# A change to a kernel

A Trainium2 kernel in raw Bass. Each change is traced through the code before it is run; then its result is given, and at the end why.

## The inputs

From the reference program:

~~~python
kernel_name = 'mk_prb_d1_jaxref_r8_2d1c0c'
~~~

The reference program's inputs, by name, type and shape:

~~~text
L0_attn_x: float32 [32, 256, 128]
L0_attn_wq: float32 [16, 128, 8]
L0_attn_bq: float32 [16, 1, 8]
L0_attn_wk: float32 [16, 128, 8]
L0_attn_bk: float32 [16, 1, 8]
L0_attn_wv: float32 [16, 128, 8]
L0_attn_bv: float32 [16, 1, 8]
L0_attn_wo: float32 [128, 128]
L0_attn_bo: float32 [128]
L0_ffn_W_r: float32 [128, 128]
L0_ffn_W_k: float32 [128, 128]
L0_ffn_W_v: float32 [128, 128]
L0_ffn_mu_r: float32 [128]
L0_ffn_mu_k: float32 [128]
~~~

## The kernel

This version passes the check below. Lines that stand in the diff are not repeated here, as marked.

~~~python
from contextlib import ExitStack
import concourse.bass as bass
from concourse import mybir
F32 = mybir.dt.float32
BF16 = mybir.dt.bfloat16
ALU = mybir.AluOpType
ACT = mybir.ActivationFunctionType
AX_X = mybir.AxisListType.X
P = 128
B, S, D = 32, 256, 128
H = 16
E = D // H
ST = S // P
SCALE = float(E) ** -0.5
EPS = 1e-5
G = 4
NG = H // G
VW = 32
Q_PARTS = "hhhmlm"
K_PARTS = "mlhhhm"
TERMS = len(Q_PARTS)
KS = TERMS * E
RG = P // 2
KZ = P - 3
Q_SLOTS = {"h": (0, 3, 1), "m": (3, 6, 2), "l": (4, 5, 1)}
K_SLOTS = {"h": (2, 5, 1), "m": (0, 6, 5), "l": (1, 2, 1)}
HALF = H // 2
PR = HALF // 2
W_Q, W_K, W_V, W_O, W_R, W_KK, W_VV = range(7)
C_BQ, C_BK, C_BV, C_MUR, C_MUK = range(5)
T_FIRST, T_LAST = -3, B
LOOP = (2, 14)
def rows_of(u):
    return u // HALF, (u % HALF) // 2, u % 2
def split_attention_ffn_kernel(nc, x, weights, columns, bo, out):
    assert all(Q_PARTS[i] == p for p, s in Q_SLOTS.items() for i in range(*s))
    assert all(K_PARTS[i] == p for p, s in K_SLOTS.items() for i in range(*s))
    spill = nc.dram_tensor("spill", [2, 2, TERMS, P, S], BF16, kind="Internal").ap()
    with ExitStack() as ctx:
        def sb(name, shape, dt=F32):
            return ctx.enter_context(nc.sbuf_tensor(name, shape, dt))
        def psum(name, shape, dt=F32):
            return ctx.enter_context(nc.psum_tensor(name, shape, dt))
        def sem(name):
            return ctx.enter_context(nc.semaphore(name))
        w = sb("w", [P, 7, D])
        col = sb("col", [P, 5])
        bo_all = sb("bo_all", [P, D])
        ident = sb("ident", [P, P])
        ident16 = sb("ident16", [P, P], BF16)
        x_in = [sb(f"x_in{i}", [P, ST, D]) for i in range(2)]
        stats = sb("stats", [P, ST, 6])
        moments = sb("moments", [P, ST, 2])
        var_eps = sb("var_eps", [P, ST])
        minus_half = sb("minus_half", [P, ST])
        rstd = sb("rstd", [P, ST])
        xn = sb("xn", [P, ST, D])
        xn_t = [sb(f"xn_t{i}", [P, 1 + S]) for i in range(2)]
        qk = sb("qk", [P, 2, S])
        qk_h = sb("qk_h", [P, 2, S], BF16)
        qk_rest = sb("qk_rest", [P, 2, S])
        qk_m = sb("qk_m", [P, 2, S], BF16)
        qk_l = sb("qk_l", [P, 2, S], BF16)
        ops = [sb(f"ops{i}", [P, 2, 3, PR, S], BF16) for i in range(2)]
        neg_max = [sb(f"neg_max{i}", [P, ST, 2, PR]) for i in range(2)]
        max_rest = [sb(f"max_rest{i}", [P, ST, 2, PR]) for i in range(2)]
        zeros = sb("zeros", [P, ST, 2, PR])
        max_parts = [sb(f"max_parts{i}", [P, ST, 2, 3, PR], BF16) for i in range(2)]
        shift = [sb(f"shift{i}", [2 * 3 * PR, S], BF16) for i in range(2)]
        probs = [sb(f"probs{i}", [P, G, ST, S]) for i in range(2)]
        val = [sb(f"val{i}", [P, ST, H, VW]) for i in range(2)]
        mixed = [sb(f"mixed{i}", [P, G // 2, S]) for i in range(2)]
        inv_den = sb("inv_den", [P, 2, ST, 2 * G])
        att = sb("att", [P, ST, 2, 2 * G, E])
        att_t = sb("att_t", [P, S])
        dx = sb("dx", [P, S])
        mixed_x = [sb(f"mixed_x{i}", [P, 2, S]) for i in range(2)]
        gate = sb("gate", [P, ST * D])
# ... lines 79 to 85 stand in the diff
        bank_exp = [psum(f"bank_exp{i}", [P, ST, S]) for i in range(2)]
        bank_val = [psum(f"bank_val{i}", [P, 2, S]) for i in range(2)]
# ... lines 88 to 93 stand in the diff
        xn_done, xn_t_psum, xn_t_done = sem("xn_done"), sem("xn_t_psum"), sem("xn_t_done")
        qk_psum, qk_done = sem("qk_psum"), sem("qk_done")
        h_done, rest1_done, m_done, l_done = sem("h_done"), sem("rest1_done"), sem("m_done"), sem("l_done")
        spill_done = sem("spill_done")
        ops_in = [sem(f"ops_in{i}") for i in range(2)]
        max_scores = [sem(f"max_scores{u}") for u in range(H)]
        max_done = [sem(f"max_done{u}") for u in range(H)]
        max_h = [sem(f"max_h{i}") for i in range(2)]
        max_rest1 = [sem(f"max_rest1_{i}") for i in range(2)]
        max_m = [sem(f"max_m{i}") for i in range(2)]
        max_split = [sem(f"max_split{i}") for i in range(2)]
        shift_psum = [sem(f"shift_psum{i}") for i in range(2)]
        shift_done = [sem(f"shift_done{i}") for i in range(2)]
        shift_in = [sem(f"shift_in{i}") for i in range(2)]
        exp_scores = [sem(f"exp_scores{u}") for u in range(H)]
        exp_done = [sem(f"exp_done{u}") for u in range(H)]
        val_psum, val_done = sem("val_psum"), sem("val_done")
        mix_psum = [sem(f"mix_psum{g}") for g in range(NG)]
        mixed_done = [sem(f"mixed_done{i}") for i in range(2)]
        tokens_psum = [sem(f"tokens_psum{i}") for i in range(2)]
        inv_done = [sem(f"inv_done{i}") for i in range(2)]
        att_done = [sem(f"att_done{i}") for i in range(2)]
        att_t_psum, att_t_done, wo_psum = sem("att_t_psum"), sem("att_t_done"), sem("wo_psum")
        dx_done, mu_dx_done, mix_tokens_done = sem("dx_done"), sem("mu_dx_done"), sem("mix_tokens_done")
        gate_psum, act_r_done, gate_done = sem("gate_psum"), sem("act_r_done"), sem("gate_done")
        act_sq_done, ffn_psum, ffn_done = sem("act_sq_done"), sem("ffn_psum"), sem("ffn_done")
        x_bo_done, rest_done, y_done = sem("x_bo_done"), sem("rest_done"), sem("y_done")
        out_done = [sem(f"out_done{i}") for i in range(2)]
        N_WEIGHT_DMAS = 3
        def after(eng, semaphore, count):
            if not isinstance(count, int) or count > 0:
                eng.wait_ge(semaphore, count)
        def steps(eng, step, transfers=()):
            def straight(t):
                def n(d):
                    return min(t + d + 1, B)
                step(t, t % 2, n, lambda d, m: 16 * m * n(d), lambda d: 16 * min((t + d) // 2 + 1, B // 2),
                     lambda d: 0 <= t + d < B)
            for t in range(T_FIRST, 2 * LOOP[0]):
                straight(t)
            with eng.Fori(*LOOP) as k:
                done = {j: eng.compute_val(k * 2 + (j + 1)) for j in range(-2, 5)}
                transferred = {(j, m): eng.compute_val(k * (32 * m) + 16 * m * (j + 1))
                               for m in transfers for j in range(-1, 4)}
                pair = {j: eng.compute_val(k * 16 + 16 * (j + 1)) for j in range(-2, 3)}
                for c in range(2):
                    step(k * 2 + c, c, lambda d, c=c: done[c + d], lambda d, m, c=c: transferred[c + d, m],
                         lambda d, c=c: pair[(c + d) // 2], lambda d: True)
            for t in range(2 * LOOP[1], T_LAST + 1):
                straight(t)
        x_dram = x.rearrange("b (n p) d -> b p n d", p=P)
        out_dram = out.rearrange("b (n p) d -> b p n d", p=P)
        block = ctx.enter_context(nc.Block())
        @block.sync
        def _(sp):
            def load_x(b, parity):
                return sp.dma_start(x_in[parity][:, :, :], x_dram[b]).then_inc(x_in_done[parity], 16)
            load_x(0, 0)
            sp.dma_start(w[:, :, :], weights).then_inc(weights_in, 16)
            sp.dma_start(col[:, :], columns).then_inc(weights_in, 16)
            sp.dma_start(bo_all[:, :], bo.partition_broadcast(P)).then_inc(weights_in, 16)
            load_x(1, 1)
            def load_ops(half, p, spilled, before):
                after(sp, spill_done, spilled)
                after(sp, ops_in[half], before)
                for r in range(2):
                    src = spill[p].rearrange("a s (e g pr) c -> g (s e) a (pr c)", e=E, pr=PR)[2 * half + r]
                    sp.dma_start(ops[p][RG * r:RG * r + KS, half, r:3:2 - r],
                                 src).then_inc(ops_in[half], 16)
            def load_shift(half, p, count, before):
                after(sp, shift_done[half], count)
                after(sp, shift_in[half], before)
# ... lines 166 to 200 stand in the diff
                    sp.dma_start(out_dram[t - 1], y[1 - p][:, :].rearrange("p (n d) -> p n d", n=ST)).then_inc(
                        out_done[1 - p], 16)
            steps(sp, step, (2, 6))
            for i in range(2):
                sp.wait_ge(out_done[i], 16 * (B // 2))
        @block.gpsimd
        def _(pool):
            nc.gpsimd.memset(ident[:, :], 0.0).then_inc(ident_zero, 1)
            pool.wait_ge(ident_zero, 1)
            nc.gpsimd.affine_select(out=ident[:, :], in_=ident[:, :], compare_op=ALU.not_equal, fill=1.0, base=0,
                                    pattern=[[-1, P]], channel_multiplier=1).then_inc(ident_made, 1)
            pool.wait_ge(weights_in, 16 * N_WEIGHT_DMAS)
            pool.wait_ge(consts_made, 1)
            def split_max(half, count, before):
                m, zero = neg_max[half], zeros[:, :, :, :]
                part = [max_parts[half][:, :, :, j, :] for j in range(3)]
                last_unit = HALF * (half + 1) - 2
                after(pool, max_done[last_unit], count)
                after(pool, shift_psum[half], before)
                nc.gpsimd.tensor_tensor(part[0], m[:, :, :, :], zero, ALU.add).then_inc(max_h[half], 1)
                pool.wait_ge(max_h[half], count)
                nc.gpsimd.tensor_tensor(max_rest[half][:, :, :, :], m[:, :, :, :], part[0],
                                        ALU.subtract).then_inc(max_rest1[half], 1)
                pool.wait_ge(max_rest1[half], count)
                nc.gpsimd.tensor_tensor(part[1], max_rest[half][:, :, :, :], zero, ALU.add).then_inc(max_m[half], 1)
                pool.wait_ge(max_m[half], count)
                nc.gpsimd.tensor_tensor(part[2], max_rest[half][:, :, :, :], part[1],
                                        ALU.subtract).then_inc(max_split[half], 1)
# ... lines 229 to 240 stand in the diff
                    pool.wait_ge(xn_t_done, n(2))
                    after(pool, mu_dx_done, n(1))
                    nc.gpsimd.tensor_tensor(dx[:, :], cur, prev, ALU.subtract).then_inc(dx_done, 1)
                    pool.wait_ge(dx_done, n(2))
                    after(pool, gate_psum, n(0))
                    nc.gpsimd.tensor_tensor(mix[:, :, :], dx[:, :].unsqueeze(1).broadcast_to([P, 2, S]),
                                            col[:, C_MUR:C_MUK + 1].unsqueeze(2).broadcast_to([P, 2, S]),
                                            ALU.mult).then_inc(mu_dx_done, 1)
                    pool.wait_ge(mu_dx_done, n(2))
                    nc.gpsimd.tensor_tensor(mix[:, :, :], mix[:, :, :], prev.unsqueeze(1).broadcast_to([P, 2, S]),
                                            ALU.add).then_inc(mix_tokens_done, 1)
                if live(2):
                    pool.wait_ge(h_done, n(2))
                    after(pool, l_done, n(1))
# ... lines 255 to 260 stand in the diff
                    nc.gpsimd.tensor_tensor(act_sq[:, :], act_r[:, :], act_r[:, :], ALU.mult).then_inc(act_sq_done, 1)
                    split_max(0, n(1), n(0))
                if live(2):
                    pool.wait_ge(m_done, n(2))
# ... lines 265 to 279 stand in the diff
        def _(act):
            act.wait_ge(weights_in, 16 * N_WEIGHT_DMAS)
            act.wait_ge(consts_made, 1)
            def move_mixed(i, count, before):
                act.wait_ge(mix_psum[2 * i + 1], count)
                after(act, tokens_psum[i], before)
                nc.scalar.copy(mixed[i][:, :, :], bank_val[i][:, :, :]).then_inc(mixed_done[i], 1)
            def move_shift(half, count, before):
                act.wait_ge(shift_psum[half], count)
                after(act, shift_in[half], before)
                nc.scalar.copy(shift[half][:, :], misc[1][0:2 * 3 * PR, 0:S // 2].bitcast(BF16)).then_inc(
                    shift_done[half], 1)
            def step(t, p, n, moved, paired, live):
                for u in range(H):
                    if live(0):
                        g = u // G
                        act.wait_ge(exp_scores[u], n(0))
                        if u % G == 0:
# ... lines 298 to 313 stand in the diff
                            after(act, rest1_done, n(1))
                            for a in range(2):
                                last = nc.scalar.activation(qk[:, a, :], misc[0][:, a * S:(a + 1) * S], ACT.Identity,
                                                            bias=col[:, C_BQ + a:C_BQ + a + 1])
                            last.then_inc(qk_done, 1)
                    if u == 6 and live(1):
                        act.wait_ge(gate_psum, n(1))
                        after(act, ffn_done, n(0))
# ... lines 322 to 362 stand in the diff
                nc.vector.reciprocal(inv_den[:, i], den).then_inc(inv_done[i], 1)
            def tokens_scale(i, count, before):
                dve.wait_ge(inv_done[i], count)
                after(dve, att_t_psum, before)
                num = misc[i][:, :].rearrange("p (n k w) -> p n k w", n=ST, w=VW)[:, :, :, 0:E]
                nc.vector.tensor_tensor(att[:, :, i], num,
                                        inv_den[:, i].unsqueeze(3).broadcast_to([P, ST, 2 * G, E]),
# ... lines 370 to 376 stand in the diff
                        hf, pr, r = rows_of(v)
                        dve.wait_ge(max_scores[v], n(1))
                        if u % HALF == 0:
# ... lines 380 to 431 stand in the diff
                        nc.vector.scalar_tensor_tensor(out=ffn[:, :], in0=gate[:, :], scalar=1.0,
                                                       in1=misc[1][:, 0:ST * D], op0=ALU.add,
                                                       op1=ALU.mult).then_inc(ffn_done, 1)
# ... lines 435 to 442 stand in the diff
                    if g == 0:
                        pe.wait_ge(val_done, t_count)
                    if g % 2 == 0:
                        after(pe, mixed_done[g // 2], before)
                for j in range(G):
                    last = nc.tensor.matmul(bank_val[g // 2][VW * j:VW * (j + 1), g % 2, :],
                                            val[parity][:, i, G * g + j, :], probs[g % 2][:, j, i, :],
                                            start=(i == 0), stop=(i == ST - 1))
                if i == ST - 1:
                    last.then_inc(mix_psum[g], 1)
            def tokens(i, count):
                pe.wait_ge(mixed_done[i], count)
                for st in range(ST):
                    for g in range(2):
                        k = st * 2 + g
# ... lines 458 to 465 stand in the diff
                                               max_parts[half][:, st].rearrange("p r j k -> p (r j k)"),
                                               ident16[:, :])
                last.then_inc(shift_psum[half], 1)
            def step(t, p, n, moved, paired, live):
                for u in range(H):
                    v = u ^ 1
                    if live(0):
                        if u % HALF == 0:
                            pe.wait_ge(shift_in[u // HALF], moved(0, 2))
                        after(pe, exp_done[(u - 2) % H], n(0) if u >= 2 else n(-1))
                    if live(1):
                        if u % HALF == 0:
                            pe.wait_ge(ops_in[u // HALF], moved(1, 2))
                        after(pe, max_done[(v - 2) % H], n(1) if v >= 2 else n(0))
                    for i in range(ST):
                        if live(0):
                            hf, pr, r = rows_of(u)
                            q, k = (ops[p][:, hf, slot, pr, :] for slot in (r, 2))
                            last = nc.tensor.matmul(bank_exp[u % 2][:, i, :], k[:, i * P:(i + 1) * P], q,
                                                    start=True, stop=True)
                            if i == ST - 1:
                                last.then_inc(exp_scores[u], 1)
                        if live(1):
                            hf, pr, r = rows_of(v)
                            q, k = (ops[1 - p][0:KZ, hf, slot, pr, :] for slot in (r, 2))
                            last = nc.tensor.matmul(bank_max[v % 2][:, i, :], q[:, i * P:(i + 1) * P], k,
                                                    start=True, stop=True)
                            if i == ST - 1:
# ... lines 494 to 511 stand in the diff
                            nc.tensor.matmul(misc[1][:, i * D:(i + 1) * D], mixed_x[1 - p][:, 0, i * P:(i + 1) * P],
# ... lines 513 to 581 stand in the diff
    import numpy as np
    import concourse.bacc as bacc
    from concourse.bass_utils import run_bass_kernel_spmd
    def by_rows(a):
        return a.reshape(2, PR, 2, -1, E).transpose(3, 4, 0, 2, 1).reshape(-1, D)
    def by_heads(a):
        return a.transpose(1, 0, 2).reshape(-1, D)
    weights = np.stack([by_rows(np.asarray(L0_attn_wq)), by_rows(np.asarray(L0_attn_wk)),
                        by_heads(np.asarray(L0_attn_wv)), np.asarray(L0_attn_wo).T, np.asarray(L0_ffn_W_r).T,
                        np.asarray(L0_ffn_W_k).T, np.asarray(L0_ffn_W_v).T], axis=1)
    columns = np.stack([by_rows(np.asarray(L0_attn_bq))[0], by_rows(np.asarray(L0_attn_bk))[0],
                        by_heads(np.asarray(L0_attn_bv))[0], np.asarray(L0_ffn_mu_r), np.asarray(L0_ffn_mu_k)], axis=1)
    arrays = {"x": np.asarray(L0_attn_x), "weights": weights, "columns": columns, "bo": np.asarray(L0_attn_bo)}
    arrays = {name: np.ascontiguousarray(a) for name, a in arrays.items()}
    nc = bacc.Bacc("TRN2", target_bir_lowering=False, num_devices=1)
    args = [nc.dram_tensor(name, a.shape, mybir.dt.from_np(a.dtype), kind="ExternalInput").ap()
            for name, a in arrays.items()]
    args.append(nc.dram_tensor("y_out", (B, S, D), F32, kind="ExternalOutput").ap())
    split_attention_ffn_kernel(nc, *args)
    r = run_bass_kernel_spmd(nc, [arrays], core_ids=[0])
    return r.results[0]["y_out"]
~~~

## The check

Each version is built for the chip and then run in the instruction-level simulator with its race detector on. The run must end, and the outputs must be finite and agree with the reference within bounds. A version can fail by a data race, a semaphore race, a deadlock, NaN or inf, wrong values, a read of memory that it has not written, or a refusal by the build. The simulator fills memory that was never written with NaN and refuses most reads of bytes that still belong to an earlier tile.

## Change 1, to the kernel above

~~~diff
--- before.py
+++ after.py
@@ -79,7 +79,7 @@
         act_r = sb("act_r", [P, S])
         act_sq = sb("act_sq", [P, S])
         ffn = sb("ffn", [P, ST * D])
-        x_bo = sb("x_bo", [P, ST, D])
+        x_bo = [sb(f"x_bo{i}", [P, ST, D]) for i in range(2)]
         rest = [sb(f"rest{i}", [P, ST * D]) for i in range(2)]
         y = [sb(f"y{i}", [P, ST * D]) for i in range(2)]
         bank_max = [psum(f"bank_max{i}", [P, ST, S]) for i in range(2)]
@@ -88,6 +88,7 @@
         misc = [psum(f"misc{i}", [P, 512]) for i in range(2)]
         weights_in = sem("weights_in")
         ident_zero, ident_made, consts_made = sem("ident_zero"), sem("ident_made"), sem("consts_made")
+        ops_made, val_made = sem("ops_made"), sem("val_made")
         x_in_done = [sem(f"x_in_done{i}") for i in range(2)]
         stats_done, moments_done, var_done, rstd_done = (sem("stats_done"), sem("moments_done"), sem("var_done"),
                                                          sem("rstd_done"))
@@ -166,35 +167,36 @@
                 for r in range(2):
                     sp.dma_start(ops[p][KZ:P, half, r],
                                  shift[half][r * 3 * PR:(r + 1) * 3 * PR, :]).then_inc(shift_in[half], 16)
+            def spill_part(p, part, tile, made, n):
+                sp.wait_ge(made, n(2))
+                for a, slots in enumerate((Q_SLOTS[part], K_SLOTS[part])):
+                    dst = spill[p, a, slots[0]:slots[1]:slots[2]].rearrange("s p c -> p s c")
+                    src = tile[:, a, :].unsqueeze(1).broadcast_to([P, len(range(*slots)), S])
+                    sp.dma_start(dst, src).then_inc(spill_done, 16)
             def step(t, p, n, moved, paired, live):
                 if live(1):
                     after(sp, exp_scores[H - 1], n(-1))
-                    if not live(-1):
-                        sp.wait_ge(consts_made, 1)
                     load_ops(1, 1 - p, moved(1, 6), moved(0, 2))
-                if live(3) and (not isinstance(t, int) or t + 3 >= 2):
-                    after(sp, x_bo_done, n(1))
-                    after(sp, xn_done, n(1))
-                    load_x(t + 3, 1 - p)
                 if live(0):
                     load_shift(1, p, n(0), moved(-1, 2))
                 if live(2):
                     after(sp, ops_in[0], moved(0, 2))
                     after(sp, ops_in[1], moved(0, 2))
                     after(sp, spill_done, moved(1, 6))
-                    for part, tile, made in (("h", qk_h, h_done), ("m", qk_m, m_done), ("l", qk_l, l_done)):
-                        sp.wait_ge(made, n(2))
-                        for a, slots in enumerate((Q_SLOTS[part], K_SLOTS[part])):
-                            count = len(range(*slots))
-                            dst = spill[p, a, slots[0]:slots[1]:slots[2]].rearrange("s p c -> p s c")
-                            src = tile[:, a, :].unsqueeze(1).broadcast_to([P, count, S])
-                            sp.dma_start(dst, src).then_inc(spill_done, 16)
+                    spill_part(p, "h", qk_h, h_done, n)
+                    spill_part(p, "m", qk_m, m_done, n)
                 if live(1):
                     load_shift(0, 1 - p, n(1), moved(0, 2))
                 if live(2):
+                    spill_part(p, "l", qk_l, l_done, n)
+                if live(4) and (not isinstance(t, int) or t + 4 >= 2):
+                    after(sp, x_bo_done, n(2))
+                    after(sp, xn_done, n(2))
+                    load_x(t + 4, p)
+                if live(2):
                     after(sp, exp_scores[HALF - 1], n(0))
                     if not live(0):
-                        sp.wait_ge(consts_made, 1)
+                        sp.wait_ge(ops_made, n(2))
                     load_ops(0, p, moved(2, 6), moved(1, 2))
                 if live(-1):
                     sp.wait_ge(y_done, n(-1))
@@ -229,12 +231,6 @@
             def step(t, p, n, moved, paired, live):
                 if live(0):
                     split_max(1, n(0), n(-1))
-                if live(1):
-                    pool.wait_ge(x_in_done[1 - p], paired(1))
-                    after(pool, rest_done, n(0))
-                    nc.gpsimd.tensor_tensor(x_bo[:, :, :], x_in[1 - p][:, :, :],
-                                            bo_all[:, :].unsqueeze(1).broadcast_to([P, ST, D]),
-                                            ALU.add).then_inc(x_bo_done, 1)
                 if live(2):
                     prev, cur = xn_t[p][:, 0:S], xn_t[p][:, 1:1 + S]
                     mix = mixed_x[p]
@@ -255,6 +251,10 @@
                     after(pool, m_done, n(1))
                     nc.gpsimd.tensor_tensor(qk_rest[:, :, :], qk[:, :, :], qk_h[:, :, :],
                                             ALU.subtract).then_inc(rest1_done, 1)
+                if live(3):
+                    pool.wait_ge(var_done, n(3))
+                    after(pool, xn_done, n(2))
+                    nc.gpsimd.tensor_tensor(rstd[:, :], var_eps[:, :], minus_half[:, :], ALU.pow).then_inc(rstd_done, 1)
                 if live(1):
                     pool.wait_ge(act_r_done, n(1))
                     after(pool, ffn_psum, n(0))
@@ -265,15 +265,17 @@
                     after(pool, spill_done, moved(1, 6))
                     nc.gpsimd.tensor_tensor(qk_l[:, :, :], qk_rest[:, :, :], qk_m[:, :, :],
                                             ALU.subtract).then_inc(l_done, 1)
-                if live(3):
-                    pool.wait_ge(var_done, n(3))
-                    after(pool, xn_done, n(2))
-                    nc.gpsimd.tensor_tensor(rstd[:, :], var_eps[:, :], minus_half[:, :], ALU.pow).then_inc(rstd_done, 1)
+                    pool.wait_ge(x_in_done[p], paired(2))
+                    after(pool, rest_done, n(0))
+                    nc.gpsimd.tensor_tensor(x_bo[p][:, :, :], x_in[p][:, :, :],
+                                            bo_all[:, :].unsqueeze(1).broadcast_to([P, ST, D]),
+                                            ALU.add).then_inc(x_bo_done, 1)
                 if live(1):
                     pool.wait_ge(ffn_done, n(1))
                     after(pool, y_done, n(-1))
                     pool.wait_ge(x_bo_done, n(1))
-                    nc.gpsimd.tensor_tensor(rest[1 - p][:, :], ffn[:, :], x_bo[:, :, :].rearrange("p n d -> p (n d)"),
+                    nc.gpsimd.tensor_tensor(rest[1 - p][:, :], ffn[:, :],
+                                            x_bo[1 - p][:, :, :].rearrange("p n d -> p (n d)"),
                                             ALU.add).then_inc(rest_done, 1)
             steps(pool, step, (6,))
         @block.scalar
@@ -298,16 +300,11 @@
                             after(act, mix_psum[(g - 2) % NG], n(0) if g >= 2 else n(-1))
                         nc.scalar.activation(probs[g % 2][:, u % G], bank_exp[u % 2][:, :, :], ACT.Exp,
                                              scale=SCALE).then_inc(exp_done[u], 1)
-                    if u == 0 and live(2):
-                        act.wait_ge(xn_t_psum, n(2))
-                        after(act, val_psum, n(0))
-                        after(act, mix_tokens_done, n(0))
-                        nc.scalar.copy(xn_t[p][:, 1:1 + S], misc[0][:, 0:S]).then_inc(xn_t_done, 1)
-                    if u == 2 and live(-1):
+                    if u == 2 and live(0):
+                        move_shift(1, n(0), moved(-1, 2))
+                    if u == 3 and live(-1):
                         move_mixed(1, n(-1), n(-2))
                     if u == 4:
-                        if live(0):
-                            move_shift(1, n(0), moved(-1, 2))
                         if live(2):
                             act.wait_ge(qk_psum, n(2))
                             after(act, h_done, n(1))
@@ -322,41 +319,48 @@
                         nc.scalar.activation(gate[:, :], misc[1][:, 0:S], ACT.Tanh, scale=0.5).then_inc(gate_done, 1)
                         after(act, act_sq_done, n(0))
                         nc.scalar.activation(act_r[:, :], misc[1][:, S:2 * S], ACT.Relu).then_inc(act_r_done, 1)
+                    if u == 9 and live(1):
+                        move_shift(0, n(1), moved(0, 2))
                     if u == 10 and live(1):
                         act.wait_ge(val_psum, n(1))
+                        if not live(0):
+                            act.wait_ge(val_made, 1)
                         after(act, mix_psum[NG - 1], n(-1))
                         nc.scalar.copy(val[1 - p][:, :, :, 0:E],
                                        misc[0][:, 0:ST * D].rearrange("p (n h e) -> p n h e", n=ST, h=H)).then_inc(
                             val_done, 1)
-                    if u == 11 and live(-1):
+                    if u == 13 and live(-1):
                         act.wait_ge(att_t_psum, n(-1))
                         after(act, wo_psum, n(-2))
                         nc.scalar.activation(att_t[:, :], misc[1][:, 0:S], ACT.Identity,
                                              bias=col[:, C_BV:C_BV + 1]).then_inc(att_t_done, 1)
                     if u == 12:
-                        if live(1):
-                            move_shift(0, n(1), moved(0, 2))
+                        if live(3):
+                            act.wait_ge(xn_t_psum, n(3))
+                            after(act, val_psum, n(1))
+                            after(act, mix_tokens_done, n(1))
+                            nc.scalar.copy(xn_t[1 - p][:, 1:1 + S], misc[0][:, 0:S]).then_inc(xn_t_done, 1)
                         if live(0):
                             move_mixed(0, n(0), n(-1))
             steps(act, step, (2,))
         @block.vector
         def _(dve):
             for i in range(2):
+                nc.vector.memset(xn_t[i][:, 0:1], 0.0)
+            nc.vector.memset(zeros[:, :, :, :], 0.0)
+            nc.vector.memset(minus_half[:, :], -0.5).then_inc(consts_made, 1)
+            def fill_ops(i):
                 nc.vector.memset(ops[i][:, :, 0:2, :, :], 0.0)
                 nc.vector.memset(ops[i][0:96, :, 2, :, :], 0.0)
-                nc.vector.memset(ops[i][96:P, :, 2, :, :], 1.0)
-                nc.vector.memset(val[i][:, :, :, :], 0.0)
-                nc.vector.memset(xn_t[i][:, 0:1], 0.0)
-            nc.vector.memset(zeros[:, :, :, :], 0.0)
-            nc.vector.memset(minus_half[:, :], -0.5)
-            dve.wait_ge(weights_in, 16 * N_WEIGHT_DMAS)
-            nc.vector.tensor_scalar(w[:, W_VV, :], w[:, W_VV, :], 0.5, None, ALU.mult)
-            dve.wait_ge(ident_made, 1)
-            nc.vector.tensor_copy(ident16[:, :], ident[:, :]).then_inc(ident_zero, 1)
-            dve.wait_ge(ident_zero, 2)
-            for i in range(2):
-                last = nc.vector.memset(val[i][:, :, :, E:E + 1], 1.0)
-            last.then_inc(consts_made, 1)
+                nc.vector.memset(ops[i][96:P, :, 2, :, :], 1.0).then_inc(ops_made, 1)
+            def fill_constants():
+                nc.vector.tensor_scalar(w[:, W_VV, :], w[:, W_VV, :], 0.5, None, ALU.mult)
+                nc.vector.tensor_copy(ident16[:, :], ident[:, :]).then_inc(consts_made, 1)
+                for i in range(2):
+                    nc.vector.memset(val[i][:, :, :, 0:E], 0.0)
+                    nc.vector.memset(val[i][:, :, :, E + 1:VW], 0.0)
+                    last = nc.vector.memset(val[i][:, :, :, E:E + 1], 1.0)
+                last.then_inc(val_made, 1)
             def tokens_inverse(i, count):
                 dve.wait_ge(tokens_psum[i], count)
                 den = misc[i][:, :].rearrange("p (n k w) -> p n k w", n=ST, w=VW)[:, :, :, E]
@@ -370,7 +374,7 @@
                                         ALU.mult).then_inc(att_done[i], 1)
             def step(t, p, n, moved, paired, live):
                 for u in range(H):
-                    if u == 8 and live(3):
+                    if u == 5 and live(3):
                         dve.wait_ge(stats_done, n(3))
                     if live(1):
                         v = u ^ 1
@@ -380,52 +384,60 @@
                             after(dve, max_split[hf], n(0))
                         nc.vector.tensor_reduce(out=neg_max[hf][:, :, r, pr], in_=bank_max[v % 2][:, :, :], axis=AX_X,
                                                 op=ALU.max, negate=True).then_inc(max_done[v], 1)
+                    if u == 4 and live(3):
+                        dve.wait_ge(x_in_done[1 - p], paired(3))
+                        for i in range(ST):
+                            last = nc.vector.bn_stats(stats[:, i, :], x_in[1 - p][:, i, :])
+                        last.then_inc(stats_done, 1)
                     if u == 5 and live(2):
                         dve.wait_ge(qk_done, n(2))
                         after(dve, spill_done, moved(1, 6))
                         after(dve, rest1_done, n(1))
                         nc.vector.tensor_copy(qk_h[:, :, :], qk[:, :, :]).then_inc(h_done, 1)
-                    if u == 6 and live(-1):
-                        tokens_inverse(0, n(-1))
+                    if u == 5 and live(3):
+                        for i in range(ST):
+                            last = nc.vector.bn_aggr(moments[:, i, :], stats[:, i, :])
+                        last.then_inc(moments_done, 1)
+                    if u == 6:
+                        if live(3):
+                            dve.wait_ge(moments_done, n(3))
+                            after(dve, rstd_done, n(2))
+                            nc.vector.tensor_scalar(var_eps[:, :], moments[:, :, 1], EPS, None,
+                                                    ALU.add).then_inc(var_done, 1)
+                        if live(-1):
+                            tokens_inverse(0, n(-1))
                     if u == 7 and live(-1):
                         tokens_scale(0, n(-1), n(-2))
                     if u == 8 and live(2):
                         dve.wait_ge(rest1_done, n(2))
                         after(dve, l_done, n(1))
                         nc.vector.tensor_copy(qk_m[:, :, :], qk_rest[:, :, :]).then_inc(m_done, 1)
-                    if u == 7 and live(3):
-                        dve.wait_ge(x_in_done[1 - p], paired(3))
-                        for i in range(ST):
-                            last = nc.vector.bn_stats(stats[:, i, :], x_in[1 - p][:, i, :])
-                        last.then_inc(stats_done, 1)
-                    if u == 8 and live(3):
-                        for i in range(ST):
-                            last = nc.vector.bn_aggr(moments[:, i, :], stats[:, i, :])
-                        last.then_inc(moments_done, 1)
-                    if u == 9:
-                        if live(-1):
-                            tokens_inverse(1, n(-1))
-                        if live(3):
-                            dve.wait_ge(moments_done, n(3))
-                            after(dve, rstd_done, n(2))
-                            nc.vector.tensor_scalar(var_eps[:, :], moments[:, :, 1], EPS, None,
-                                                    ALU.add).then_inc(var_done, 1)
-                    if u == 10 and live(-1):
-                        tokens_scale(1, n(-1), n(-2))
-                    if u == 12 and live(3):
+                    if u == 9 and live(3):
                         dve.wait_ge(rstd_done, n(3))
                         after(dve, xn_t_psum, n(2))
                         for i in range(ST):
                             last = nc.vector.tensor_scalar(xn[:, i, :], x_in[1 - p][:, i, :], moments[:, i, 0:1],
                                                            rstd[:, i:i + 1], ALU.subtract, ALU.mult)
                         last.then_inc(xn_done, 1)
-                    if u == 13 and live(-1):
+                    if u == 10:
+                        if live(-1):
+                            tokens_inverse(1, n(-1))
+                        if not live(2):
+                            dve.wait_ge(weights_in, 16 * N_WEIGHT_DMAS)
+                            dve.wait_ge(ident_made, 1)
+                            fill_constants()
+                            fill_ops(0)
+                        elif not live(1):
+                            fill_ops(1)
+                    if u == 11 and live(-1):
+                        tokens_scale(1, n(-1), n(-2))
+                    if u == 15 and live(-1):
                         dve.wait_ge(wo_psum, n(-1))
                         dve.wait_ge(rest_done, n(-1))
                         after(dve, out_done[1 - p], paired(-3))
                         nc.vector.tensor_tensor(y[1 - p][:, :], misc[0][:, 0:ST * D], rest[1 - p][:, :],
                                                 ALU.add).then_inc(y_done, 1)
-                    if u == 14 and live(1):
+                    if u == 15 and live(1):
                         dve.wait_ge(ffn_psum, n(1))
                         dve.wait_ge(gate_done, n(1))
                         after(dve, rest_done, n(0))
@@ -435,8 +447,7 @@
             steps(dve, step, (6,))
         @block.tensor
         def _(pe):
-            pe.wait_ge(weights_in, 16 * N_WEIGHT_DMAS)
-            pe.wait_ge(consts_made, 1)
+            pe.wait_ge(ident_made, 1)
             def mix_values(g, i, t_count, before, parity):
                 if i == 0:
                     pe.wait_ge(exp_done[G * g + G - 1], t_count)
@@ -458,8 +469,10 @@
                         last = nc.tensor.transpose(misc[i][:, k * P:(k + 1) * P],
                                                    mixed[i][:, g, st * P:(st + 1) * P], ident[:, :])
                 last.then_inc(tokens_psum[i], 1)
-            def transpose_shift(half, count):
+            def transpose_shift(half, count, live):
                 pe.wait_ge(max_split[half], count)
+                if not live(0):
+                    pe.wait_ge(consts_made, 2)
                 dst = misc[1][0:2 * 3 * PR, 0:S // 2].bitcast(BF16)
                 for st in range(ST):
                     last = nc.tensor.transpose(dst[:, st * P:(st + 1) * P],
@@ -494,18 +507,23 @@
                                 last.then_inc(max_scores[v], 1)
                     if u in (0, 1) and live(-1):
                         mix_values(3, u, n(-1), n(-2), 1 - p)
-                    if u == 3 and live(0):
+                    if u == 2 and live(0):
                         pe.wait_ge(ffn_done, n(0))
-                        transpose_shift(1, n(0))
+                        transpose_shift(1, n(0), live)
                     if u in (2, 3) and live(2):
                         a = u - 2
                         if a == 0:
                             pe.wait_ge(xn_t_done, n(2))
+                            after(pe, y_done, n(-2))
+                            if not live(1):
+                                pe.wait_ge(weights_in, 16 * N_WEIGHT_DMAS)
                         last = nc.tensor.matmul(misc[0][:, a * S:(a + 1) * S], w[:, W_Q + a, :],
                                                 xn_t[p][:, 1:1 + S], start=True, stop=True)
                         if a == 1:
                             last.then_inc(qk_psum, 1)
-                    if u == 4 and live(1):
+                    if u in (4, 7) and live(0):
+                        mix_values(0, (4, 7).index(u), n(0), n(-1), p)
+                    if u == 5 and live(1):
                         pe.wait_ge(mix_tokens_done, n(1))
                         after(pe, shift_done[1], n(0))
                         for i in range(ST):
@@ -513,69 +531,67 @@
                                              w[:, W_R, :], start=True, stop=True)
                         nc.tensor.matmul(misc[1][:, S:2 * S], w[:, W_KK, :], mixed_x[1 - p][:, 1, :],
                                          start=True, stop=True).then_inc(gate_psum, 1)
-                    if u == 5 and live(-1):
+                    if u == 6 and live(-1):
                         after(pe, qk_done, n(2))
                         if not live(2):
                             after(pe, y_done, n(-2))
                         tokens(0, n(-1))
-                    if u in (6, 7) and live(0):
-                        mix_values(0, u - 6, n(0), n(-1), p)
-                    if u == 8 and live(-1):
-                        after(pe, gate_done, n(1))
-                        after(pe, act_r_done, n(1))
+                    if u in (8, 11) and live(0):
+                        mix_values(1, (8, 11).index(u), n(0), n(-1), p)
+                    if u == 9 and live(1):
+                        pe.wait_ge(gate_done, n(1))
+                        pe.wait_ge(act_r_done, n(1))
+                        transpose_shift(0, n(1), live)
+                        after(pe, att_done[0], n(-1))
+                        if not live(-1):
+                            pe.wait_ge(qk_done, n(2))
+                        for i in range(ST):
+                            last = nc.tensor.matmul(misc[0][:, i * D:(i + 1) * D],
+                                                    xn_t[1 - p][:, 1 + i * P:1 + (i + 1) * P], w[:, W_V, :],
+                                                    start=True, stop=True)
+                        last.then_inc(val_psum, 1)
+                    if u == 10 and live(-1):
+                        after(pe, shift_done[0], n(1))
                         if not live(1):
                             after(pe, shift_done[1], n(0))
                             after(pe, att_t_done, n(-2))
                         tokens(1, n(-1))
-                    if u == 9 and live(1):
-                        after(pe, att_done[0], n(-1))
-                        if not live(-1):
-                            pe.wait_ge(qk_done, n(2))
-                        for i in range(ST):
-                            last = nc.tensor.matmul(misc[0][:, i * D:(i + 1) * D],
-                                                    xn_t[1 - p][:, 1 + i * P:1 + (i + 1) * P], w[:, W_V, :],
-                                                    start=True, stop=True)
-                        last.then_inc(val_psum, 1)
-                    if u in (10, 11) and live(0):
-                        mix_values(1, u - 10, n(0), n(-1), p)
-                    if u == 10 and live(-1):
+                    if u == 11 and live(3):
+                        pe.wait_ge(xn_done, n(3))
+                        after(pe, val_done, n(1))
+                        if not live(1):
+                            after(pe, qk_done, n(2))
+                            after(pe, xn_t_done, n(2))
+                        for i in range(ST):
+                            last = nc.tensor.transpose(misc[0][:, i * P:(i + 1) * P], xn[:, i, :], ident[:, :])
+                        last.then_inc(xn_t_psum, 1)
+                    if u in (12, 13) and live(0):
+                        mix_values(2, u - 12, n(0), n(-1), p)
+                    if u == 12 and live(-1):
                         for i in range(2):
                             pe.wait_ge(att_done[i], n(-1))
                         for st in range(ST):
                             last = nc.tensor.transpose(misc[1][:, st * P:(st + 1) * P],
                                                        att[:, st].rearrange("p i k e -> p (i k e)"), ident[:, :])
                         last.then_inc(att_t_psum, 1)
-                    if u == 11 and live(1):
-                        after(pe, att_t_done, n(-1))
-                        if not live(-1):
-                            pe.wait_ge(gate_done, n(1))
-                            pe.wait_ge(act_r_done, n(1))
-                        transpose_shift(0, n(1))
-                    if u == 12 and live(-1):
+                    if u == 14 and live(-1):
                         pe.wait_ge(att_t_done, n(-1))
-                        after(pe, val_done, n(1))
+                        after(pe, xn_t_done, n(3))
+                        if not live(3):
+                            pe.wait_ge(val_done, n(1))
                         for i in range(ST):
                             last = nc.tensor.matmul(misc[0][:, i * D:(i + 1) * D], att_t[:, i * P:(i + 1) * P],
                                                     w[:, W_O, :], start=True, stop=True)
                         last.then_inc(wo_psum, 1)
-                    if u == 13 and live(1):
+                    if u == 15 and live(1):
                         pe.wait_ge(act_sq_done, n(1))
-                        pe.wait_ge(shift_done[0], n(1))
+                        after(pe, att_t_done, n(-1))
+                        if not live(-1):
+                            pe.wait_ge(shift_done[0], n(1))
                         for i in range(ST):
                             last = nc.tensor.matmul(misc[1][:, i * D:(i + 1) * D], act_sq[:, i * P:(i + 1) * P],
                                                     w[:, W_VV, :], start=True, stop=True)
                         last.then_inc(ffn_psum, 1)
-                    if u in (14, 15) and live(0):
-                        mix_values(2, u - 14, n(0), n(-1), p)
-                    if u == 15 and live(3):
-                        pe.wait_ge(xn_done, n(3))
-                        after(pe, y_done, n(-1))
-                        if not live(-1):
-                            after(pe, val_done, n(1))
-                            after(pe, qk_done, n(2))
-                        for i in range(ST):
-                            last = nc.tensor.transpose(misc[0][:, i * P:(i + 1) * P], xn[:, i, :], ident[:, :])
-                        last.then_inc(xn_t_psum, 1)
             steps(pe, step, (2,))
 def kernel(L0_attn_x, L0_attn_wq, L0_attn_bq, L0_attn_wk, L0_attn_bk, L0_attn_wv, L0_attn_bv, L0_attn_wo, L0_attn_bo,
            L0_ffn_W_r, L0_ffn_W_k, L0_ffn_W_v, L0_ffn_mu_r, L0_ffn_mu_k):
~~~

### Trace

1. Hunks in order.
 - `x_bo` becomes two buffers; new semaphores `ops_made`, `val_made`.
 - SP: `spill_part` is factored out, the "l" spill moves after `load_shift(0, ...)`, `load_x(t + 3, 1 - p)` becomes `load_x(t + 4, p)`, and the `consts_made` waits become one `ops_made` wait.
 - Pool: `rstd` moves earlier; `x_bo` moves to `live(2)` with `x_in[p]`, `x_bo[p]`; `rest` reads `x_bo[1 - p]`.
 - ACT: the `xn_t` copy moves to the previous step's u=12 (`live(3)`), shift, mixed and `att_t` copies move, and a `val_made` wait is added.
 - DVE: setup is split into a short prologue plus `fill_ops(i)` and `fill_constants()`, called inside `step` at u=10; the norm chain moves to u=4 to 9.
 - PE: prologue waits shrink to `ident_made`, and uses of `misc[0]` and `misc[1]` are reordered.

2. Space. `x_bo` adds ST*D*4 = 1024 bytes per partition. Growth is small, so no sum is needed.

3. x_in. Is `x_in[p]` overwritten while it is still read? At t=-2, `load_x(2, 0)` waits `x_bo_done` >= n(2)=1 and `xn_done` >= 1. Batch 0's bn_stats precedes its `xn_done` through `stats_done` and `moments_done`. At a middle t=10, batch 14 replaces batch 12 after counts of 13. The last load is t=27, batch 31. Closed by `after(sp, x_bo_done, n(2))`. In the loop, `paired(3)` with c=1 asks `pair[2]`, and n(3) asks `done[4]`; both keys exist.

4. x_bo. Batch t+2 writes `x_bo[p]`; its earlier user is batch t's `rest`. The write waits `rest_done` >= n(0)=t+1. `rest` for t+1 reads `x_bo[1 - p]`, written one step before, under `x_bo_done` n(1). Closed.

5. misc[0] on PE, middle step.
 - QK at u=2 comes after `y_done` n(-2), the previous step's last reader.
 - tokens(0) at u=6 comes after `qk_done`.
 - V at u=9 comes after `att_done[0]`.
 - The transpose at u=11 comes after `val_done`.
 - W_O at u=14 comes after `xn_t_done` n(3).

 Each user waits for the reader before it.

6. misc[1] on PE.
 - shift 1 at u=2 comes after `ffn_done` n(0).
 - gate at u=5 comes after `shift_done[1]`.
 - shift 0 at u=9 comes after `gate_done` and `act_r_done`.
 - tokens(1) at u=10 comes after `shift_done[0]`.
 - `att_t` at u=12 comes after `att_done`.
 - ffn at u=15 comes after `att_t_done`.

 Closed.

7. xn_t. The ACT copy of batch t+3 into `xn_t[1 - p]` displaces batch t+1. Its late readers are V (`val_psum` n(1)) and Pool's mix (`mix_tokens_done` n(1)); both are waited for. Column 0 comes from the DVE prologue, whose `consts_made` increment Pool waits for.

8. Start of the run.
 - t=-3, DVE: u=4 to 9 need `x_in_done` and Pool's `rstd_done`. Pool needs `weights_in` and `consts_made` >= 1, both available. No cycle.
 - u=10: `not live(2)` (t+2=-1), so `fill_constants()` and `fill_ops(0)` run. `consts_made` reaches 2, `val_made` 1, `ops_made` 1.
 - t=-2: `not live(1)`, so `fill_ops(1)` runs and `ops_made` reaches 2.
 - SP waits `ops_made` >= n(2): 1 at t=-2, 2 at t=-1.
 - PE's first use of `ident16` waits `consts_made` >= 2, and its first use of the scaled `W_VV` comes later in the same step, t=-1.
 - ACT's first `val` write waits `val_made`.

 The start is covered.

9. End of the run. Does the guard on the fills also hold late? `live` is `lambda d: 0 <= t + d < B`. The straight tail runs t=28 to 32. At t=30, t+2=32, so `live(2)` is False. The only conditions are `if u == 10:` and `if not live(2):`; no test says t < 0. DVE therefore executes `fill_constants()` and `fill_ops(0)` again at t=30, and again at t=31 and 32. The waits on `weights_in` and `ident_made` are already met and hold nothing back. In the Fori loop `live` is True, so nothing happens there.

10. What do the repeated fills touch at t=30 (p=0)? They touch `w[:, W_VV]`, `ident16`, both `val` buffers and all of `ops[0]`. Batch 30 is in its exp phase: PE reads `ops[0]` through `ops[p][:, hf, slot, pr, :]` for u=0 to 15 and `val[0]` in `mix_values`. Is any of this ordered with DVE's u=10 fills?
 - Before the fills, DVE's reduction at u=10 waits `max_scores[11]`, which PE raises at its own u=10. The skill page on TensorE states that matmuls complete in program order, so PE's reads up to there are ordered.
 - PE at u=11 waits `max_done[(10-2)]` = `max_done[8]`, raised by DVE at u=9. At u=12 it waits `max_done[11]`, raised by the u=10 reduction before the fills.
 - `exp_done` comes from ACT, which has no wait on these fills: `val_made` is awaited only under `not live(0)`, and `ops_made` only by SP at the start.

 So PE's `ops[0]` reads at u=11 and 12, and `mix_values(1, 1, ...)` reading `val[0]` at u=11, are unordered with DVE's memsets of the same bytes.

11. ACT at t=30, u=10 copies batch 31 into `val[1][:, :, :, 0:E]`, under `val_psum`, `mix_psum[3]` and its own queue order. DVE memsets `val[1][:, :, :, 0:E]` in the same span. `after(act, mix_psum[NG - 1], n(-1))` concerns PE's old reads only. This is a second unordered pair, write against write.

12. Values would be damaged too: `W_VV` is halved once more before the ffn matmul of batch 31 (PE's u=15 waits `max_done[12]`, raised at DVE's u=13, after the fill), and zeroed `ops[0]` slots spoil batch 30's later scores. These errors show only in the final comparison, while the race detector meets the accesses of steps 10 and 11 during the run. No wait in these tail steps points to a hang.

13. Forecast: the reordered main pipeline holds, but the setup guard `if not live(2)` is true again in the drain. At t=30 the memsets of `ops[0]` and `val` run beside PE reads and an ACT write with no semaphore between them. A data race is met first; wrong values rank behind it.

Verdict before the run: it fails with a data race (chance of passing: 4 in 100).

### Result

The version failed with a data race.

~~~text
RaceCondition: Single-core race (core 0)
WRITE(val0) without proper synchronization with prior op READ(val0) which is PE instruction #3805, but this WRITE is only synchronized with PE instructions through #3800.
Prior Instruction I-4199 :  PE Matmult out=[dt.float32@bank_val0_set+256:[[512, 32], [1, 256]]] in=[dt.float32@probs1_set+256:[[2048, 128], [1, 256]], dt.float32@val0_set+640:[[1024, 128], [1, 32]]] start_tensor_calc=False stop_tensor_calc=True tile_size=(128, 32) tile_position=(0, 0) 
Current Instruction I-2390 : DVE Memset out=[dt.float32@val0_set:[[1024, 128], [32, 32], [1, 8]]] mode=Const constant=0 
~~~

## Trying a fix

Steps 9 and 10 found it: #3805 is `mix_values(1, 1, ...)` at t=30, u=11; #3800 is the last `tokens(1)` transpose, whose `tokens_psum[1]` DVE awaited before memset I-2390. The guards need a lower-end test; `elif not live(1)` receives one too, lest it catch t=31 and 32.

~~~diff
--- before.py
+++ after.py
@@ -423,10 +423,10 @@
                         if live(-1):
                             tokens_inverse(1, n(-1))
-                        if not live(2):
+                        if live(3) and not live(2):
                             dve.wait_ge(weights_in, 16 * N_WEIGHT_DMAS)
                             dve.wait_ge(ident_made, 1)
                             fill_constants()
                             fill_ops(0)
-                        elif not live(1):
+                        elif live(2) and not live(1):
                             fill_ops(1)
                     if u == 11 and live(-1):
~~~

`live(3) and not live(2)` holds only at t=-3, and `live(2) and not live(1)` only at t=-2, so each fill runs once and none runs at t=30 to 32. `consts_made` still reaches 2, `val_made` 1 and `ops_made` 2, as the waits ask. The remaining risk is a second fault in the reordered drain, at t=30 to 32; the `misc` waits there recount correctly, so a pass is likely. Chance of passing: 92 in 100.

The patched version passed the check.

The run confirms that the pipeline passes once each fill keeps to its start step; it was not run on a chip. The patch cures the fault: the late memsets are gone and no wait is added. It gives up neither an overlap nor a part of the change. Both guards changed together, so the run does not test the `elif` hunk alone; by the code it would otherwise select t=31 and 32. No further place shows the slip.

## Why change 1 failed

By the code's definition, `live` is `0 <= t + d < B`, so its negation is true on both sides of the range and selects a start step only together with a second test. Before the change the fills stood ahead of `steps(dve, step, (6,))` and ran once.

A chip would be harmed (not run): the Trainium skill's overview calls unsynced concurrent access a real hazard. By the code, `W_VV` is also halved again.

The trace in hindsight. The forecast was right. Step 9 decided it by evaluating `live(2)` at t=30, and step 10 named the reported pair. Recounted, the tail steps 28 to 32, `max_done[8]` from DVE's u=9, `max_done[11]` from u=10 and `max_done[12]` from u=13 all hold. Step 10 omitted the `tokens_psum[1]` wait before the fill, which leaves its finding intact. The result settles the `val[0]` pair only; the `ops[0]` pair of step 10, the `val[1]` pair of step 11 and the value damage of step 12 were not run separately. The patched version has none of them, since the late fills are gone.

To carry over. When one-time setup moves into a pipelined step under a negated liveness guard such as `not live(d)`, evaluate the guard in the drain as well as the fill, because a two-sided range test is false at both ends.
